# A change to a kernel

A Trainium2 kernel in raw Bass. Each change is traced through the code before it is run; then its result is given, and at the end why.

## The inputs

From the reference program:

~~~python
kernel_name = 'mk_adaln_attn_ffn_d1_seqx_r4_bd2cd5'
~~~

The reference program's inputs, by name, type and shape:

~~~text
x: float32 [16, 256, 256]
itok_B_0_8: int32 [16]
itok_B_0_15: int32 [16]
L0_cond_W1: float32 [10, 256, 64]
L0_cond_b1: float32 [10, 64]
L0_cond_W2: float32 [10, 64, 256]
L0_cond_b2: float32 [10, 256]
L0_cond_gamma: float32 [10, 256]
L0_cond_beta: float32 [10, 256]
L0_attn_segment_pos: int32 [2, 512]
L0_attn_Wq: float32 [256, 256]
L0_attn_Wk: float32 [16, 256]
L0_attn_Wv: float32 [16, 256]
L0_attn_Wf: float32 [256, 256]
L0_attn_bf: float32 [256]
L0_cond2_fc1_w: float32 [1024, 256]
L0_cond2_fc1_b: float32 [1024]
L0_cond2_fc2_w: float32 [192, 1024]
L0_cond2_fc2_b: float32 [192]
L0_cond2_experts_w: float32 [16, 64, 1024]
L0_cond2_experts_b: float32 [16, 64]
L0_ffn_w1_w: float32 [1024, 256]
L0_ffn_w1_s: float32 [1024]
L0_ffn_w2_w: float32 [1024, 256]
L0_ffn_w2_s: float32 [1024]
L0_ffn_h1_w: float32 [1024, 1024]
L0_ffn_h1_s: float32 [1024]
L0_ffn_h2_w: float32 [1024, 1024]
L0_ffn_h2_s: float32 [1024]
L0_ffn_w3_w: float32 [256, 1024]
L0_ffn_w3_s: float32 [256]
~~~

## The kernel

This version passes the check below. Parts that the changes do not touch are left out, as marked.

~~~python
from contextlib import ExitStack
import numpy as np
import concourse.bass as bass
from concourse import mybir
F32 = mybir.dt.float32
F32R = mybir.dt.float32r
BF16 = mybir.dt.bfloat16
I32 = mybir.dt.int32
U32 = mybir.dt.uint32
ALU = mybir.AluOpType
ACT = mybir.ActivationFunctionType
AX = mybir.AxisListType
P = 128
B, T, D = 16, 256, 256
KD = D // P
NT = T // P
TOK = B * T
L, A = 10, 64
NH, HD = 16, 16
NP = NH // 2
SLOT = 64
MAX_ROW = 3 * HD
HID = 1024
KH = HID // P
E, PART = 16, 64
SHARED = D - PART
EPS = 1e-5
QSCALE = HD ** -0.5
HEAD = 1
HEAD_STARTED = "xa_split expert_split y_ready yc_split out_ready unit_mm prod_ready act_ready y_stored x1_stored x1_out c_act out_stored".split()
TW = 512
TILES = TOK // TW
BT = TW // T
# ... lines 34 to 36 left out
H2_AT = H1_AT + KH * HID
W3_AT = H2_AT + KH * HID
FFN_COLS = W3_AT + KH * D
LATE = (2, 5)
C_UNITS = 4 * KH + KD
FILLS = 6
UNITS = 2 * FILLS
SHARE = FFN_COLS // B
CHECK = FFN_COLS // TILES
def max_fill(f):
    return (0, 4 * f, 4) if f < 2 else (1, 2 * (f - 2), 2)
def score_fill(f):
    if f in LATE:
        return 4 * LATE.index(f), 4, P, P
    return 2 * [0, 1, None, 2, 3][f], 2, 0, 0
def build(nc, x_t, x_tok, lang, expert, cond_w1, cond_w2, cond_vec, w_qv, w_k, w_f, b_f, ident_d, mask_d, key_row_d,
          fc1_w, fc1_b, fc2_w, fc2_b, exp_w, exp_b, ffn_d, ffn_s, out_t):
    ctx = ExitStack()
    with ctx:
        def sb(name, shape, dt=F32, where=ctx):
            return where.enter_context(nc.sbuf_tensor(name, shape, dt))
        def sem(name):
            return ctx.enter_context(nc.semaphore(name))
        banks = [ctx.enter_context(nc.psum_tensor(f"bank{i}", [P, 512], F32)) for i in range(8)]
        ring, side, max_bank, score_bank = banks[0:2], banks[2:4], banks[4:6], banks[6:8]
        ffn_scratch = nc.dram_tensor("ffn_scratch", (P, FFN_COLS), F32).ap()
        x1_scratch = nc.dram_tensor("x1_scratch", (P, KD, TOK), F32).ap()
        y_scratch = nc.dram_tensor("y_scratch", (P, KD, TOK), F32).ap()
# ... lines 65 to 89 left out
                yc_loaded yc_hi yc_split resid2_loaded sil_ready prod_ready c_mm c_act c_hi c_ready
                out_ready out_stored""".split():
            s[name] = sem(name)
        early = ExitStack()
        fc1_hi = sb("fc1_hi", [P, KD, HID], F32R, early)
        fc1_lo = sb("fc1_lo", [P, KD, HID], F32R, early)
        one = ExitStack()
        xt = sb("xt", [P, KD, T], F32, one)
        xtok = sb("xtok", [P, NT, D], F32, one)
        w1c = sb("w1c", [P, KD, A], F32, one)
        w2c = sb("w2c", [A + 1, D], F32, one)
        vec = sb("vec", [P, 5], F32, one)
        wqv = sb("wqv", [P, KD, D + HD], F32, one)
        wk = sb("wk", [P, KD, P], F32, one)
        wf = sb("wf", [P, KD, D], F32, one)
        bf = sb("bf", [P, KD], F32, one)
        ident = sb("ident", [P, P], F32, one)
        ident_b = sb("ident_b", [P, P], BF16, one)
        mask = sb("mask", [P, 4, P], BF16, one)
        key_row = sb("key_row", [P, 1], F32, one)
        h_t = sb("h_t", [A + 1, T], F32, one)
        u = sb("u", [P, NT, D], F32, one)
        stats = sb("stats", [P, NT, 6], F32, one)
        moments = sb("moments", [P, NT, 2], F32, one)
        veps = sb("veps", [P, NT], F32, one)
        half = sb("half", [P, NT], F32, one)
        rstd = sb("rstd", [P, NT], F32, one)
        norm = sb("norm", [P, NT, D], F32, one)
        norm_t = sb("norm_t", [P, KD, T], F32, one)
        q_parts = sb("q_parts", [P, NT, NH, SLOT], F32, one)
        q_t = [sb(f"q_t{i}", [P, NP, T], F32R, one) for i in range(2)]
        keys = [sb(f"keys{i}", [P, T], F32R, one) for i in range(2)]
        values = [sb(f"values{i}", [P, NT, 32], F32, one) for i in range(2)]
        keys_new = sb("keys_new", [P, T], F32R, one)
        values_new = sb("values_new", [P, NT, 32], F32, one)
        pv = sb("pv", [P, 4, T], F32, one)
        neg_max = sb("neg_max", [P, NT, NP, 2], F32, one)
        m2 = sb("m2", [P, NT, 2, 2, NP], F32, one)
        m_t = sb("m_t", [4 * NP, T], F32R, one)
        p0 = sb("p0", [P, 4, 2, 2, T], F32, one)
        p1 = sb("p1", [P, 2, 2, 4, P], F32, one)
# ... lines 131 to 137 left out
        two = ExitStack()
# ... lines 139 to 160 left out
        block = ctx.enter_context(nc.Block())
        def is_first(n):
            return isinstance(n, int) and n == 0
        def all_iterations(eng, iteration):
            iteration(-1, 1, True, True, False, False)
            iteration(0, 0, True, True, True, False)
            with eng.Fori(0, (B - 4) // 2) as pair:
                for step in (1, 2):
                    iteration(2 * pair + step, step % 2, True, True, True, True)
            iteration(B - 3, 1, True, True, True, True)
            iteration(B - 2, 0, False, True, True, True)
            iteration(B - 1, 1, False, False, True, True)
        def settle(eng, name):
            eng.sem_inc(s[name], 1)
        @block.sync
        def _(sp):
            def load_front(n):
                l = sp.value_load(lang[0:1, bass.ds(n, 1)], min_val=0, max_val=L - 1)
                if not is_first(n):
                    sp.wait_ge(s["adapted_mm"], n)
                sp.dma_start(xt[:, :, :], x_t[:, :, bass.ds(n * T, T)]).then_inc(s["front_loaded"], 16)
                sp.dma_start(w1c[:, :, :], cond_w1[bass.ds(l, 1)].rearrange("a p k h -> p (a k) h")).then_inc(s["front_loaded"], 16)
                sp.dma_start(w2c[:, :], cond_w2[bass.ds(l, 1)].rearrange("a p h -> p (a h)")).then_inc(s["front_loaded"], 16)
                if not is_first(n):
                    sp.wait_ge(s["u_out"], n)
                    sp.wait_ge(s["norm_t_out"], n)
                    settle(sp, "sp_settled")
                sp.dma_start(xtok[:, :, :], x_tok[bass.ds(n, 1)].rearrange("a p t d -> p (a t) d")).then_inc(s["front_loaded"], 16)
                sp.dma_start(vec[:, :], cond_vec[bass.ds(l, 1)].rearrange("a p c -> p (a c)")).then_inc(s["front_loaded"], 16)
            def load_resid(b):
                if not is_first(b):
                    sp.wait_ge(s["x1_out"], HEAD + KD * b)
                sp.dma_start(resid[:, :, :], x_t[:, :, bass.ds(b * T, T)]).then_inc(s["resid_loaded"], 16)
            def move_maxima(n, odd):
                sp.wait_ge(s["max_t_out"], n + 1)
                settle(sp, "sp_settled")
                for par in range(2):
                    for part in range(2):
                        row, at = SLOT * par + MAX_ROW + part, (2 * par + part) * NP
                        sp.dma_start(q_t[odd][row:row + 1, :, :].bitcast(F32), m_t[at:at + NP, :].bitcast(F32)).then_inc(s["maxima_moved"], 16)
            def store_x1(b):
                sp.wait_ge(s["x1_out"], HEAD + KD * (b + 1))
                sp.dma_start(x1_scratch[:, :, bass.ds(b * T, T)], x1[:, :, :]).then_inc(s["x1_stored"], 16)
            def store_ffn(b):
                cols = bass.ds(b * SHARE, SHARE)
                sp.dma_start(ffn_scratch[:, cols], ffn_d[:, cols]).then_inc(s["ffn_copied"], 16)
            def load_ffn(b):
                cols = bass.ds(b * SHARE, SHARE)
                sp.wait_ge(s["ffn_copied"], 16 * (b + 1))
                settle(sp, "sp_settled")
                sp.dma_start(ffn_w[:, cols].bitcast(F32), ffn_scratch[:, cols]).then_inc(s["ffn_loaded"], 16)
# ... lines 212 to 216 left out
            sp.dma_start(bf[:, :], b_f).then_inc(s["const_loaded"], 16)
            sp.dma_start(mask[:, :, :], mask_d).then_inc(s["const_loaded"], 16)
            sp.dma_start(key_row[:, :], key_row_d).then_inc(s["const_loaded"], 16)
            load_resid(0)
            sp.dma_start(fc1_raw[:, :], fc1_w[:, 0]).then_inc(s["raw_loaded"], 16)
# ... lines 222 to 258 left out
            def load_expert(t):
                for j in range(BT):
                    e = sp.value_load(expert[0:1, bass.ds(t * BT + j, 1)], min_val=0, max_val=E - 1)
                    sp.dma_start(exp_raw[:, j], exp_w[bass.ds(e, 1)].rearrange("a p k h -> p (a k) h")).then_inc(s["expert_loaded"], 16)
                    sp.dma_start(fc2_bias[SHARED - P:P, 1 + j:2 + j], exp_b[bass.ds(e, 1)].rearrange("a p o -> p (a o)")).then_inc(s["bias_loaded"], 16)
            sp.dma_start(fc2_bias[:, 0:1], fc2_b[0]).then_inc(s["bias_loaded"], 16)
            for j in range(BT):
                sp.dma_start(fc2_bias[0:SHARED - P, 1 + j:2 + j], fc2_b[1, 0:SHARED - P]).then_inc(s["bias_loaded"], 16)
            def load_x(t):
                sp.wait_ge(s["xa_split"], HEAD + t)
                sp.dma_start(xa[:, :, :], x1_scratch[:, :, bass.ds(t * TW, TW)]).then_inc(s["xa_loaded"], 16)
            def cond2_tile(t, more):
                if not is_first(t):
# ... lines 272 to 281 left out
                sp.wait_ge(s["y_ready"], HEAD + (1 + BT) * (t + 1))
                sp.dma_start(y_scratch[:, :, bass.ds(t * TW, TW)], y[:, :, :]).then_inc(s["y_stored"], 16)
            with sp.Fori(0, TILES - 1) as t:
                cond2_tile(t, True)
# ... lines 286 to 288 left out
            def load_y(t):
                sp.wait_ge(s["yc_split"], HEAD + t)
                sp.dma_start(yc[:, :, :], y_scratch[:, :, bass.ds(t * TW, TW)]).then_inc(s["yc_loaded"], 16)
            def ffn_tile(t, more):
                if not is_first(t):
                    sp.wait_ge(s["out_ready"], HEAD + KD * t)
                sp.dma_start(resid2[:, :, :], x1_scratch[:, :, bass.ds(t * TW, TW)]).then_inc(s["resid2_loaded"], 16)
                if more:
                    load_y(t + 1)
                sp.wait_ge(s["out_ready"], HEAD + KD * (t + 1))
                sp.dma_start(out_t[:, :, bass.ds(t * TW, TW)], outs[:, :, :]).then_inc(s["out_stored"], 16)
            with sp.Fori(0, TILES - 1) as t:
                ffn_tile(t, True)
            ffn_tile(TILES - 1, False)
            sp.wait_ge(s["out_stored"], HEAD + 16 * TILES)
        @block.gpsimd
        def _(pool):
            for name in HEAD_STARTED:
                pool.sem_inc(s[name], HEAD)
            nc.gpsimd.memset(q_parts[:, :, :, :], 0.0).then_inc(s["const_made"], 1)
            nc.gpsimd.memset(half[:, :], -0.5).then_inc(s["const_made"], 1)
            nc.gpsimd.memset(values_new[:, :, :], 0.0).then_inc(s["const_made"], 1)
            pool.wait_ge(s["const_made"], 3)
            nc.gpsimd.memset(values_new[:, :, HD:HD + 1], 1.0).then_inc(s["const_made"], 1)
            nc.gpsimd.memset(ones[:, :], 1.0).then_inc(s["const_made"], 1)
            pool.wait_ge(s["const_loaded"], 112)
            nc.gpsimd.tensor_copy(ident_b[:, :], ident[:, :]).then_inc(s["ident_made"], 1)
            def rstd_of(n):
                pool.wait_ge(s["veps_ready"], n + 1)
                if isinstance(n, int) and n == 0:
                    pool.wait_ge(s["const_made"], 5)
                nc.gpsimd.tensor_tensor(rstd[:, :], veps[:, :], half[:, :], ALU.pow).then_inc(s["rstd_ready"], 1)
            def high_again(n, t):
                pool.wait_ge(s["q_hi"], NT * n + t + 1)
                settle(pool, "pool_settled")
                nc.gpsimd.tensor_copy(q_parts[:, t, :, 2 * HD:3 * HD], q_parts[:, t, :, 0:HD]).then_inc(s["q_again"], 1)
            def move_keys(n, odd, late):
                pool.wait_ge(s["keys_low"], n + 1)
                pool.wait_ge(s["keys_out"], n + 1)
                if late:
                    pool.wait_ge(s["score_mm"], UNITS * (n - 1))
                settle(pool, "pool_settled")
                nc.gpsimd.tensor_copy(keys[odd][:, :], keys_new[:, :].bitcast(F32)).then_inc(s["keys_moved"], 1)
            def move_values(n, odd, late):
                pool.wait_ge(s["qv_out"], NT * (n + 1))
                if late:
                    pool.wait_ge(s["late_mm"], n - 1)
                settle(pool, "pool_settled")
                nc.gpsimd.tensor_copy(values[odd][:, :, :], values_new[:, :, :]).then_inc(s["values_moved"], 1)
            def causal(b, f):
                pool.wait_ge(s["exp_done"], UNITS * b + 2 * f + 2)
                settle(pool, "pool_settled")
                first = score_fill(f)[0]
                v = p1[:, first // 4] if f in LATE else p0[:, first // 2]
                v = v.rearrange("p a c t -> p (a c) t")[:, :, 0:P]
                nc.gpsimd.affine_select(out=v, in_=v, compare_op=ALU.is_ge, fill=0.0, base=0,
                                        pattern=[[0, v.shape[1]], [1, P]], channel_multiplier=-1).then_inc(s["masked"], 1)
            def iteration(b, odd, front, maxima, softmax, tail):
# ... lines 347 to 369 left out
            all_iterations(pool, iteration)
            pool.wait_ge(s["masked"], FILLS * B)
            pool.sem_inc(s["phase1_over"], 1)
            pool.wait_ge(s["phase1_over"], 4)
            pool.wait_ge(s["x1_stored"], HEAD + 16 * B)
            nc.gpsimd.memset(bits[:, :], 0.0).then_inc(s["bits_step"], 1)
            with pool.Fori(0, TILES) as t:
                pool.wait_ge(s["expert_loaded"], 16 * BT * (t + 1))
                pool.wait_ge(s["unit_mm"], HEAD + (KH + KD) * t)
                settle(pool, "pool_settled")
                for j in range(BT):
                    nc.gpsimd.tensor_copy(fc2b_hi[:, :, j, SHARED - P:P], exp_raw[:, j]).then_inc(s["expert_hi"], 1)
                pool.wait_ge(s["expert_hi"], BT * (t + 1))
                for j in range(BT):
                    nc.gpsimd.tensor_tensor(fc2b_lo[:, :, j, SHARED - P:P], exp_raw[:, j], fc2b_hi[:, :, j, SHARED - P:P].bitcast(F32), ALU.subtract).then_inc(s["expert_split"], 1)
            pool.wait_ge(s["expert_split"], HEAD + BT * TILES)
            pool.sem_inc(s["phase2_over"], 1)
        @block.scalar
        def _(act):
            def hidden(n):
                act.wait_ge(s["hidden_mm"], n + 1)
                nc.scalar.activation(h_t[0:A, :], side[0][0:A, 0:T], ACT.Relu, bias=vec[0:A, 4:5]).then_inc(s["hidden_out"], 1)
            def affine(n):
                act.wait_ge(s["norm_t_mm"], n + 1)
                for k in range(KD):
                    last = nc.scalar.activation(norm_t[:, k, :], side[0][:, k * T:(k + 1) * T], ACT.Identity,
                                                bias=vec[:, 2 + k:3 + k], scale=vec[:, k:k + 1])
                last.then_inc(s["norm_t_out"], 1)
            def queries_out(n, odd, t, j):
                act.wait_ge(s["q_t_mm"], 4 * n + 2 * t + j + 1)
                nc.scalar.activation(q_t[odd][:, 4 * j:4 * (j + 1), t * P:(t + 1) * P], ring[j][:, :].rearrange("p (c t) -> p c t", c=4),
                                     ACT.Copy).then_inc(s["q_t_out"], 1)
            def exponential(b, u):
                act.wait_ge(s["score_mm"], UNITS * b + u + 1)
                f, par = u // 2, u % 2
                first = score_fill(f)[0]
                dst = p1[:, first // 4, par] if f in LATE else p0[:, first // 2, par]
                nc.scalar.activation(dst.rearrange("p c t -> p (c t)"), score_bank[par][:, :], ACT.Exp).then_inc(s["exp_done"], 1)
            def products_out(b, late):
                act.wait_ge(s["late_mm" if late else "early_mm"], b + 1)
                g = 2 if late else 0
                nc.scalar.activation(pv[:, g:g + 2, :], ring[0 if late else 1][:, :].rearrange("p (g t) -> p g t", g=2),
                                     ACT.Copy).then_inc(s["late_out" if late else "early_out"], 1)
            def attention_out(b):
                act.wait_ge(s["att_t_mm"], b + 1)
                nc.scalar.activation(att_t[:, :, :], side[1][:, :].rearrange("p (k t) -> p k t", k=KD), ACT.Copy).then_inc(s["att_t_out"], 1)
            def maxima_out(n):
                act.wait_ge(s["max_t_mm"], n + 1)
                if not is_first(n):
                    act.wait_ge(s["maxima_moved"], 64 * n)
                nc.scalar.activation(m_t[:, :], max_bank[1][0:4 * NP, 0:T], ACT.Copy).then_inc(s["max_t_out"], 1)
            def iteration(b, odd, front, maxima, softmax, tail):
                if maxima:
# ... lines 423 to 445 left out
                if maxima:
                    maxima_out(b + 1)
            act.wait_ge(s["front_loaded"], 80)
            hidden(0)
            affine(0)
# ... lines 451 to 483 left out
        def _(dve):
            def add_adapted(n):
                dve.wait_ge(s["adapted_mm"], n + 1)
                nc.vector.tensor_tensor(u[:, :, :], side[1][:, :].rearrange("p (t d) -> p t d", t=NT), xtok[:, :, :], ALU.add).then_inc(s["u_out"], 1)
                dve.wait_ge(s["u_out"], n + 1)
                for t in range(NT):
                    nc.vector.bn_stats(stats[:, t, :], u[:, t, :]).then_inc(s["stats_ready"], 1)
                dve.wait_ge(s["stats_ready"], NT * (n + 1))
                settle(dve, "dve_settled")
                for t in range(NT):
                    nc.vector.bn_aggr(moments[:, t, :], stats[:, t, :]).then_inc(s["moments_ready"], 1)
                dve.wait_ge(s["moments_ready"], NT * (n + 1))
                nc.vector.tensor_scalar(veps[:, :], moments[:, :, 1], EPS, None, ALU.add).then_inc(s["veps_ready"], 1)
            def normalise(n):
                dve.wait_ge(s["rstd_ready"], n + 1)
                for t in range(NT):
                    nc.vector.tensor_scalar(norm[:, t, :], u[:, t, :], moments[:, t, 0:1], rstd[:, t:t + 1],
                                            ALU.subtract, ALU.mult).then_inc(s["norm_ready"], 1)
            def keys_of(n):
                dve.wait_ge(s["keys_mm"], n + 1)
                if not is_first(n):
                    dve.wait_ge(s["keys_moved"], n)
                src = side[0]
                nc.vector.tensor_scalar(keys_new[:, :], src[:, 0:T], key_row[:, :], None, ALU.add).then_inc(s["keys_hi"], 1)
                dve.wait_ge(s["keys_hi"], n + 1)
                nc.vector.tensor_tensor(keys_new[32:64, :], src[32:64, 0:T], keys_new[32:64, :].bitcast(F32), ALU.subtract).then_inc(s["keys_low"], 1)
                nc.vector.tensor_tensor(keys_new[96:128, :], src[96:128, 0:T], keys_new[96:128, :].bitcast(F32), ALU.subtract).then_inc(s["keys_out"], 1)
            def queries_of(n, t):
                dve.wait_ge(s["qv_mm"], NT * n + t + 1)
                if not is_first(n):
                    dve.wait_ge(s["values_moved"], n)
                src = max_bank[0] if t else side[1]
                q = src[:, 0:D].rearrange("p (h c) -> p h c", h=NH)
                nc.vector.tensor_scalar(q_parts[:, t, :, 0:HD].bitcast(F32R), q, QSCALE, None, ALU.mult).then_inc(s["q_hi"], 1)
                dve.wait_ge(s["q_hi"], NT * n + t + 1)
                nc.vector.scalar_tensor_tensor(out=q_parts[:, t, :, HD:2 * HD].bitcast(F32R), in0=q, scalar=QSCALE, in1=q_parts[:, t, :, 0:HD],
                                               op0=ALU.mult, op1=ALU.subtract).then_inc(s["q_low"], 1)
                nc.vector.tensor_copy(values_new[:, t, 0:HD], src[:, D:D + HD]).then_inc(s["qv_out"], 1)
            def maximum(n, u):
                dve.wait_ge(s["max_mm"], UNITS * n + u + 1)
                t, first, pairs = max_fill(u // 2)
                nc.vector.tensor_reduce(neg_max[:, t, first:first + pairs, u % 2],
                                        max_bank[u % 2][:, :].rearrange("p (c k) -> p c k", c=pairs),
                                        AX.X, ALU.max, negate=True).then_inc(s["max_out"], 1)
            def split_fc1(k):
                dve.wait_ge(s["raw_loaded"], 48 + 16 * k)
                nc.vector.tensor_copy(fc1_hi[:, k, :], fc1_raw[:, :]).then_inc(s["fc1_hi_made"], 1)
                dve.wait_ge(s["fc1_hi_made"], k + 1)
                nc.vector.tensor_tensor(fc1_lo[:, k, :], fc1_raw[:, :], fc1_hi[:, k, :].bitcast(F32), ALU.subtract).then_inc(s["fc1_split"], 1)
            def split_maxima(b):
                dve.wait_ge(s["max_out"], UNITS * (b + 1))
                nm = neg_max[:, :, :, :].rearrange("p t c a -> p t a c")
                nc.vector.tensor_copy(m2[:, :, :, 0, :].bitcast(F32R), nm).then_inc(s["m2_hi"], 1)
                dve.wait_ge(s["m2_hi"], b + 1)
                nc.vector.tensor_tensor(m2[:, :, :, 1, :].bitcast(F32R), nm, m2[:, :, :, 0, :], ALU.subtract).then_inc(s["m2_ready"], 1)
            def attention(b, t):
                dve.wait_ge(s["pv_t_mm"], NT * b + t + 1)
                o = side[t][:, :].rearrange("p (h c) -> p h c", h=NH)
                nc.vector.reciprocal(recip[:, t, :], o[:, :, HD]).then_inc(s["recip_done"], 1)
                dve.wait_ge(s["recip_done"], NT * b + t + 1)
                nc.vector.tensor_tensor(att[:, t, :].rearrange("p (h c) -> p h c", h=NH), o[:, :, 0:HD],
                                        recip[:, t, :].rearrange("p (h c) -> p h c", c=1).broadcast_to([P, NH, HD]), ALU.mult).then_inc(s["att_out"], 1)
            def add_residual(b):
                dve.wait_ge(s["resid_loaded"], 16 * (b + 1))
                dve.wait_ge(s["x1_stored"], HEAD + 16 * b)
                dve.wait_ge(s["proj_mm"], b + 1)
                for m in range(KD):
                    nc.vector.scalar_tensor_tensor(out=x1[:, m, :], in0=side[0][:, m * T:(m + 1) * T], scalar=bf[:, m:m + 1], in1=resid[:, m, :],
                                                   op0=ALU.add, op1=ALU.add).then_inc(s["x1_out"], 1)
            def iteration(b, odd, front, maxima, softmax, tail):
                if not maxima:
# ... lines 555 to 586 left out
                if front:
                    queries_of(b + 2, 1)
            def split_x(t):
                dve.wait_ge(s["xa_loaded"], 16 * (t + 1))
                if not is_first(t):
                    dve.wait_ge(s["unit_mm"], HEAD + (KH + KD) * (t - 1) + KH)
                nc.vector.tensor_copy(xa_hi[:, :, :], xa[:, :, :]).then_inc(s["xa_hi"], 1)
                dve.wait_ge(s["xa_hi"], t + 1)
                nc.vector.tensor_tensor(xa_lo[:, :, :], xa[:, :, :], xa_hi[:, :, :].bitcast(F32), ALU.subtract).then_inc(s["xa_split"], 1)
            nc.vector.memset(h_t[A:A + 1, :], 1.0).then_inc(s["row_made"], 1)
            dve.wait_ge(s["front_loaded"], 80)
            add_adapted(0)
            normalise(0)
            dve.wait_ge(s["const_made"], 5)
            dve.wait_ge(s["const_loaded"], 112)
            keys_of(0)
            queries_of(0, 0)
            queries_of(0, 1)
            all_iterations(dve, iteration)
            split_fc1(1)
            split_x(0)
            attention(B - 1, 0)
            attention(B - 1, 1)
# ... lines 610 to 615 left out
            def split_y(t):
                dve.wait_ge(s["yc_loaded"], 16 * (t + 1))
                if is_first(t):
                    dve.wait_ge(s["unit_mm"], HEAD + (KH + KD) * (TILES - 1) + KH)
                else:
                    dve.wait_ge(s["c_mm"], C_UNITS * (t - 1) + 2 * KH)
                nc.vector.tensor_copy(yc_hi[:, :, :], yc[:, :, :]).then_inc(s["yc_hi"], 1)
                dve.wait_ge(s["yc_hi"], t + 1)
                nc.vector.tensor_tensor(yc_lo[:, :, :], yc[:, :, :], yc_hi[:, :, :].bitcast(F32), ALU.subtract).then_inc(s["yc_split"], 1)
            def or_bits(t):
                dve.wait_ge(s["bits_step"], t + 1)
                nc.vector.tensor_tensor(bits[:, :], bits[:, :], ffn_w[:, bass.ds(t * CHECK, CHECK)].bitcast(U32), ALU.bitwise_or).then_inc(s["bits_step"], 1)
            def split_fc2b():
                for j in range(BT):
                    nc.vector.tensor_copy(fc2b_hi[:, :, j, 0:SHARED - P], fc2_raw[:, :, P:SHARED]).then_inc(s["fc2_hi_made"], 1)
                dve.wait_ge(s["fc2_hi_made"], 1 + BT)
                for j in range(BT):
                    nc.vector.tensor_tensor(fc2b_lo[:, :, j, 0:SHARED - P], fc2_raw[:, :, P:SHARED], fc2b_hi[:, :, j, 0:SHARED - P].bitcast(F32),
                                            ALU.subtract).then_inc(s["fc2_split"], 1)
            def cond2_tile(t, more):
# ... lines 636 to 647 left out
                else:
                    split_y(0)
                    dve.wait_ge(s["bits_step"], TILES + 1)
                    nc.vector.tensor_scalar(bits[:, :], bits[:, :], 0xFFF, None, ALU.bitwise_and).then_inc(s["bits_step"], 1)
                    dve.wait_ge(s["bits_step"], TILES + 2)
                    nc.vector.tensor_reduce(bits_top[:, :], bits[:, :], AX.X, ALU.max).then_inc(s["bits_step"], 1)
# ... lines 654 to 658 left out
                dve.wait_ge(s["unit_mm"], HEAD + (KH + KD) * t + KH + 1)
                nc.vector.tensor_scalar(y[:, 0, :], banks[6][:, :], fc2_bias[:, 0:1], None, ALU.add).then_inc(s["y_ready"], 1)
                dve.wait_ge(s["unit_mm"], HEAD + (KH + KD) * t + KH + 2)
                for j in range(BT):
                    nc.vector.tensor_scalar(y[:, 1, j * T:(j + 1) * T], banks[7][:, j * T:(j + 1) * T], fc2_bias[:, 1 + j:2 + j], None, ALU.add).then_inc(s["y_ready"], 1)
            def split_fc2a():
                dve.wait_ge(s["fc2_loaded"], 16)
                nc.vector.tensor_copy(fc2a_hi[:, :, :], fc2_raw[:, :, 0:P]).then_inc(s["fc2_hi_made"], 1)
                dve.wait_ge(s["fc2_hi_made"], 1)
                nc.vector.tensor_tensor(fc2a_lo[:, :, :], fc2_raw[:, :, 0:P], fc2a_hi[:, :, :].bitcast(F32), ALU.subtract).then_inc(s["fc2_split"], 1)
# ... lines 669 to 678 left out
            dve.wait_ge(s["phase2_over"], 4)
            def split(dst_hi, dst_lo, src, done):
                nc.vector.tensor_copy(dst_hi, src).then_inc(s["c_hi"], 1)
                dve.wait_ge(s["c_hi"], done + 1)
                nc.vector.tensor_tensor(dst_lo, src, dst_hi.bitcast(F32), ALU.subtract).then_inc(s["c_ready"], 1)
            def ffn_tile(t, more):
                for m in range(KH):
# ... lines 686 to 689 left out
                    nc.vector.scalar_tensor_tensor(out=h_raw[:, m % 2, :], in0=banks[(2 * m + 1) % 8][:, :], scalar=SC_W2[:, m:m + 1],
                                                   in1=sil[:, m % 2, :], op0=ALU.mult, op1=ALU.mult).then_inc(s["prod_ready"], 1)
                    dve.wait_ge(s["prod_ready"], HEAD + KH * t + m + 1)
                    split(h_hi[0][:, m, :], h_lo[0][:, m, :], h_raw[:, m % 2, :], 3 * KH * t + m)
# ... lines 694 to 699 left out
                dve.wait_ge(s["resid2_loaded"], 16 * (t + 1))
                if not is_first(t):
                    dve.wait_ge(s["out_stored"], HEAD + 16 * t)
                for m in range(KD):
                    dve.wait_ge(s["c_mm"], C_UNITS * t + 4 * KH + m + 1)
                    nc.vector.scalar_tensor_tensor(out=outs[:, m, :], in0=banks[6 + m][:, :], scalar=SC_W3[:, m:m + 1], in1=resid2[:, m, :],
                                                   op0=ALU.mult, op1=ALU.add).then_inc(s["out_ready"], 1)
            with dve.Fori(0, TILES - 1) as t:
                ffn_tile(t, True)
            ffn_tile(TILES - 1, False)
        @block.tensor
        def _(pe):
            mm = nc.tensor.matmul
            def half_rows(par):
                return slice(SLOT * par, SLOT * (par + 1))
            def adapter_in(n, tail):
                pe.wait_ge(s["front_loaded"], 80 * (n + 1))
                if not is_first(n):
                    pe.wait_ge(s["keys_out"], n)
                    if tail:
                        pe.wait_ge(s["x1_out"], HEAD + KD * (n - 3))
                for k in range(KD):
                    last = mm(side[0][0:A, 0:T], w1c[:, k, :], xt[:, k, :], start=k == 0, stop=k == KD - 1)
                last.then_inc(s["hidden_mm"], 1)
            def adapter_out(n):
                pe.wait_ge(s["hidden_out"], n + 1)
                if not is_first(n):
                    pe.wait_ge(s["qv_out"], NT * (n - 1) + 1)
                for t in range(NT):
                    last = mm(side[1][:, t * D:(t + 1) * D], h_t[:, t * P:(t + 1) * P], w2c[:, :], start=True, stop=True)
                last.then_inc(s["adapted_mm"], 1)
            def norm_transposed(n, tail):
                pe.wait_ge(s["norm_ready"], NT * (n + 1))
                if tail:
                    pe.wait_ge(s["att_out"], NT * (n - 3) + 1)
                for k in range(KD):
                    for t in range(NT):
                        last = nc.tensor.transpose(side[0][:, k * T + t * P:k * T + (t + 1) * P], norm[:, t, k * P:(k + 1) * P], ident[:, :])
                last.then_inc(s["norm_t_mm"], 1)
            def project_keys(n):
                pe.wait_ge(s["norm_t_out"], n + 1)
                for k in range(KD):
                    last = mm(side[0][:, 0:T], wk[:, k, :], norm_t[:, k, :], start=k == 0, stop=k == KD - 1)
                last.then_inc(s["keys_mm"], 1)
            def project_queries(n, t, tail):
                if t == 0:
                    if tail:
                        pe.wait_ge(s["att_t_out"], n - 2)
                elif not is_first(n):
                    pe.wait_ge(s["max_out"], UNITS * n)
                dst = max_bank[0] if t else side[1]
                for k in range(KD):
                    last = mm(dst[:, 0:D + HD], norm_t[:, k, t * P:(t + 1) * P], wqv[:, k, :], start=k == 0, stop=k == KD - 1)
                last.then_inc(s["qv_mm"], 1)
# ... lines 754 to 759 left out
                elif tail and (t, j) == (1, 0):
                    pe.wait_ge(s["late_out"], n - 1)
                elif t == 1:
                    pe.wait_ge(s["q_t_out"], 4 * n + j + 1)
                for c in range(4):
                    pair = 4 * j + c
                    last = nc.tensor.transpose(ring[j][:, c * P:(c + 1) * P], q_parts[:, t, 2 * pair:2 * pair + 2, :], ident[:, :])
                last.then_inc(s["q_t_mm"], 1)
            def max_scores(n, odd, u):
                t, first, pairs = max_fill(u // 2)
                par = u % 2
                if par == 0:
                    pe.wait_ge(s["q_t_out"], 4 * n + 2 * t + first // 4 + 1)
                if u == 0:
                    pe.wait_ge(s["keys_moved"], n + 1)
                    pe.wait_ge(s["qv_out"], NT * (n + 1))
                elif u == 1 and not is_first(n):
                    pe.wait_ge(s["max_t_out"], n)
                elif u >= 2:
                    pe.wait_ge(s["max_out"], UNITS * n + u - 1)
                keys_seen = P * (t + 1)
                r = half_rows(par)
                for c in range(pairs):
                    mm(max_bank[par][:, c * keys_seen:(c + 1) * keys_seen], q_t[odd][r, first + c, t * P:(t + 1) * P], keys[odd][r, 0:keys_seen],
                       start=c == 0, stop=False)
                diag = max_bank[par][:, :].rearrange("p (h k) -> p h k", h=pairs)[:, :, keys_seen - P:keys_seen]
                mm(diag, ident_b[:, :], mask[:, 0:pairs, :], start=False, stop=True).then_inc(s["max_mm"], 1)
            def maxima_transposed(n):
                pe.wait_ge(s["m2_ready"], n + 1)
                for t in range(NT):
                    last = nc.tensor.transpose(max_bank[1][0:4 * NP, t * P:(t + 1) * P], m2[:, t].rearrange("p a i c -> p (a i c)"), ident[:, :])
                last.then_inc(s["max_t_mm"], 1)
            def scores(b, odd, u):
                if u == 0:
                    pe.wait_ge(s["maxima_moved"], 64 * (b + 1))
                if u >= 2 or not is_first(b):
                    pe.wait_ge(s["exp_done"], UNITS * b + u - 1)
                first, pairs, k0, q0 = score_fill(u // 2)
                par = u % 2
                r = half_rows(par)
                mm(score_bank[par][:, :].rearrange("p (c t) -> p c t", c=pairs), keys[odd][r, k0:k0 + P], q_t[odd][r, first:first + pairs, q0:T],
                   start=True, stop=True).then_inc(s["score_mm"], 1)
            def products(b, odd, late, maxima):
                pe.wait_ge(s["masked"], FILLS * b + (6 if late else 3))
                if late and maxima:
                    pe.wait_ge(s["q_t_out"], 4 * (b + 2) + 1)
                elif late:
                    pe.wait_ge(s["late_out"], b)
                elif maxima:
                    pe.wait_ge(s["q_t_out"], 4 * (b + 2))
                else:
                    pe.wait_ge(s["early_out"], b)
                if not late:
                    pe.wait_ge(s["values_moved"], b + 1)
                dst = ring[0 if late else 1]
                for g in (2, 3) if late else (0, 1):
                    at = (g % 2) * T
                    for key_tile in range(NT):
                        for j in range(4):
                            c, par = j // 2, j % 2
                            rows = slice(32 * j, 32 * (j + 1))
                            if key_tile == 0:
                                last = mm(dst[rows, at:at + T], values[odd][:, 0, :], p0[:, g, par, c, :], start=True, stop=False)
                            else:
                                last = mm(dst[rows, at + P:at + T], values[odd][:, 1, :], p1[:, g // 2, par, 2 * (g % 2) + c, :],
                                          start=False, stop=True)
                last.then_inc(s["late_mm" if late else "early_mm"], 1)
            def products_transposed(b, t, front):
                if t == 0:
# ... lines 829 to 842 left out
            def attention_transposed(b):
                pe.wait_ge(s["att_out"], NT * (b + 1))
                for k in range(KD):
                    for t in range(NT):
                        last = nc.tensor.transpose(side[1][:, k * T + t * P:k * T + (t + 1) * P], att[:, t, k * P:(k + 1) * P], ident[:, :])
                last.then_inc(s["att_t_mm"], 1)
            def project_out(b, front):
                pe.wait_ge(s["att_t_out"], b + 1)
                if front:
                    pe.wait_ge(s["keys_out"], b + 4)
                for m in range(KD):
                    for k in range(KD):
                        last = mm(side[0][:, m * T:(m + 1) * T], wf[:, k, m * P:(m + 1) * P], att_t[:, k, :], start=k == 0, stop=k == KD - 1)
                last.then_inc(s["proj_mm"], 1)
# ... lines 857 to 924 left out
                if tail:
                    project_out(b - 1, front)
                if softmax:
                    scores(b, odd, 10)
                    scores(b, odd, 11)
                if maxima:
                    maxima_transposed(b + 1)
                if front:
                    project_queries(b + 2, 1, tail)
            pe.wait_ge(s["row_made"], 1)
            adapter_in(0, False)
            adapter_out(0)
            pe.wait_ge(s["const_loaded"], 112)
            pe.wait_ge(s["const_made"], 5)
            pe.wait_ge(s["ident_made"], 1)
            norm_transposed(0, False)
            project_keys(0)
            project_queries(0, 0, False)
            project_queries(0, 1, False)
            all_iterations(pe, iteration)
            products(B - 1, 1, True, False)
            products_transposed(B - 1, 0, False)
            products_transposed(B - 1, 1, False)
            attention_transposed(B - 1)
            project_out(B - 1, False)
            pe.wait_ge(s["late_mm"], B)
            pe.wait_ge(s["proj_mm"], B)
# ... lines 952 to 979 left out
            pe.wait_ge(s["bits_max"], 1)
            mm(banks[2][0:1, 0:1], low_bits[:, :], ones[:, :], start=True, stop=True).then_inc(s["bits_summed"], 1)
            pe.wait_ge(s["flag_ready"], 1)
            pe.sem_inc(s["phase2_over"], 1)
            def ffn(dt):
                def w_at(at, k, width, m):
                    w = ffn_w[:, at + k * width + m * P:at + k * width + (m + 1) * P]
                    return w if dt is F32R else w.bitcast(dt)
                def v_at(v, k):
                    return v[:, k, :] if dt is F32R else v[:, k, :].bitcast(dt)
                def part(bank, at, width, m, hi, lo, tiles, k, ready):
                    if ready is not None and m == 0:
                        pe.wait_ge(s["c_ready"], ready + k + 1)
                    for i, v in enumerate((hi, lo)):
                        last = mm(bank, w_at(at, k, width, m), v_at(v, k), start=k == 0 and i == 0, stop=k == tiles - 1 and i == 1)
                    if k == tiles - 1:
                        last.then_inc(s["c_mm"], 1)
                def unit(bank, at, width, m, hi, lo, tiles, ready):
                    for k in range(tiles):
                        part(bank, at, width, m, hi, lo, tiles, k, ready)
# ... lines 1000 to 1032 left out
def tiles(a):
    a = np.ascontiguousarray(a)
    return np.ascontiguousarray(a.reshape(-1, P, a.shape[-1]).transpose(1, 0, 2))
def kernel(**inputs):
# ... lines 1037 to 1053 left out
    a["cond_vec"] = vec
    a["w_qv"] = tiles(np.concatenate([g["L0_attn_Wq"].T, g["L0_attn_Wv"].T], 1))
    wk = z((D, P), np.float32)
    for at in (0, 16, 32, 64, 80, 96):
        wk[:, at:at + HD] = g["L0_attn_Wk"].T
    a["w_k"] = tiles(wk)
    a["w_f"] = tiles(g["L0_attn_Wf"].T)
    a["b_f"] = g["L0_attn_bf"].reshape(KD, P).T
    a["ident_d"] = np.eye(P, dtype=np.float32)
    q, k = np.arange(P)[:, None, None], np.arange(P)[None, None, :]
    a["mask_d"] = np.broadcast_to(np.where(k > q, -1e30, 0.0), (P, 4, P)).astype(ml_dtypes.bfloat16)
    key_row = z((P, 1), np.float32)
    for par in range(2):
        key_row[SLOT * par + MAX_ROW:SLOT * par + MAX_ROW + 2] = -1.0
    a["key_row_d"] = key_row
    a["fc1_w"] = tiles(g["L0_cond2_fc1_w"].T)
    a["fc1_b"] = g["L0_cond2_fc1_b"].reshape(KH, P).T
    a["fc2_w"] = tiles(g["L0_cond2_fc2_w"].T)
    fc2_b = z((2, P, 1), np.float32)
    fc2_b.reshape(-1)[0:SHARED] = g["L0_cond2_fc2_b"]
    a["fc2_b"] = fc2_b
    a["exp_w"] = g["L0_cond2_experts_w"].reshape(E, PART, KH, P).transpose(0, 3, 2, 1)
    a["exp_b"] = g["L0_cond2_experts_b"].reshape(E, PART, 1)
    a["ffn_d"] = np.concatenate([tiles(g[f"L0_ffn_{n}_w"].T).reshape(P, -1) for n in ("w1", "w2", "h1", "h2", "w3")], 1)
    a["ffn_s"] = np.concatenate([g[f"L0_ffn_{n}_s"].reshape(-1, P).T for n in ("w1", "w2", "h1", "h2", "w3")], 1)
    nc = _bacc.Bacc("TRN2", target_bir_lowering=False, num_devices=1)
    arrays, args = {}, {}
    for name, v in a.items():
        v = np.ascontiguousarray(v)
        arrays[f"in_{name}"] = v
        args[name] = nc.dram_tensor(f"in_{name}", v.shape, mybir.dt.from_np(v.dtype), kind="ExternalInput").ap()
    out_t = nc.dram_tensor("out_t", (P, KD, TOK), F32, kind="ExternalOutput").ap()
# ... lines 1086 to 1090 left out
~~~

## The check

Each version is built for the chip and then run in the instruction-level simulator with its race detector on. The run must end, and the outputs must be finite and agree with the reference within bounds. A version can fail by a data race, a semaphore race, a deadlock, NaN or inf, wrong values, a read of memory that it has not written, or a refusal by the build. The simulator fills memory that was never written with NaN and refuses most reads of bytes that still belong to an earlier tile.

## Change 1, to the kernel above

~~~diff
--- before.py
+++ after.py
@@ -43,8 +43,8 @@
 UNITS = 2 * FILLS
 SHARE = FFN_COLS // B
 CHECK = FFN_COLS // TILES
-def max_fill(f):
-    return (0, 4 * f, 4) if f < 2 else (1, 2 * (f - 2), 2)
+def max_unit(u):
+    return (0, 2 * u, 2) if u < 4 else (1, u - 4, 1)
 def score_fill(f):
     if f in LATE:
         return 4 * LATE.index(f), 4, P, P
@@ -96,7 +96,7 @@
         one = ExitStack()
         xt = sb("xt", [P, KD, T], F32, one)
         xtok = sb("xtok", [P, NT, D], F32, one)
-        w1c = sb("w1c", [P, KD, A], F32, one)
+        w1c = sb("w1c", [P, KD, P], F32, one)
         w2c = sb("w2c", [A + 1, D], F32, one)
         vec = sb("vec", [P, 5], F32, one)
         wqv = sb("wqv", [P, KD, D + HD], F32, one)
@@ -106,7 +106,7 @@
         ident = sb("ident", [P, P], F32, one)
         ident_b = sb("ident_b", [P, P], BF16, one)
         mask = sb("mask", [P, 4, P], BF16, one)
-        key_row = sb("key_row", [P, 1], F32, one)
+        key_row = sb("key_row", [P, 3], F32, one)
         h_t = sb("h_t", [A + 1, T], F32, one)
         u = sb("u", [P, NT, D], F32, one)
         stats = sb("stats", [P, NT, 6], F32, one)
@@ -118,7 +118,7 @@
         norm_t = sb("norm_t", [P, KD, T], F32, one)
         q_parts = sb("q_parts", [P, NT, NH, SLOT], F32, one)
         q_t = [sb(f"q_t{i}", [P, NP, T], F32R, one) for i in range(2)]
-        keys = [sb(f"keys{i}", [P, T], F32R, one) for i in range(2)]
+        keys = [sb(f"keys{i}", [P, 2, T], F32R, one) for i in range(2)]
         values = [sb(f"values{i}", [P, NT, 32], F32, one) for i in range(2)]
         keys_new = sb("keys_new", [P, T], F32R, one)
         values_new = sb("values_new", [P, NT, 32], F32, one)
@@ -179,7 +179,9 @@
                 if not is_first(n):
                     sp.wait_ge(s["adapted_mm"], n)
                 sp.dma_start(xt[:, :, :], x_t[:, :, bass.ds(n * T, T)]).then_inc(s["front_loaded"], 16)
-                sp.dma_start(w1c[:, :, :], cond_w1[bass.ds(l, 1)].rearrange("a p k h -> p (a k) h")).then_inc(s["front_loaded"], 16)
+                if is_first(n):
+                    sp.wait_ge(s["row_made"], 2)
+                sp.dma_start(w1c[:, :, 0:A], cond_w1[bass.ds(l, 1)].rearrange("a p k h -> p (a k) h")).then_inc(s["front_loaded"], 16)
                 sp.dma_start(w2c[:, :], cond_w2[bass.ds(l, 1)].rearrange("a p h -> p (a h)")).then_inc(s["front_loaded"], 16)
                 if not is_first(n):
                     sp.wait_ge(s["u_out"], n)
@@ -328,7 +330,9 @@
                 if late:
                     pool.wait_ge(s["score_mm"], UNITS * (n - 1))
                 settle(pool, "pool_settled")
-                nc.gpsimd.tensor_copy(keys[odd][:, :], keys_new[:, :].bitcast(F32)).then_inc(s["keys_moved"], 1)
+                for par in range(2):
+                    nc.gpsimd.tensor_scalar(keys[odd][:, par, :], keys_new[:, :].bitcast(F32), key_row[:, 1 + par:2 + par], None,
+                                            ALU.mult).then_inc(s["keys_moved"], 1)
             def move_values(n, odd, late):
                 pool.wait_ge(s["qv_out"], NT * (n + 1))
                 if late:
@@ -502,9 +506,9 @@
             def keys_of(n):
                 dve.wait_ge(s["keys_mm"], n + 1)
                 if not is_first(n):
-                    dve.wait_ge(s["keys_moved"], n)
+                    dve.wait_ge(s["keys_moved"], 2 * n)
                 src = side[0]
-                nc.vector.tensor_scalar(keys_new[:, :], src[:, 0:T], key_row[:, :], None, ALU.add).then_inc(s["keys_hi"], 1)
+                nc.vector.tensor_scalar(keys_new[:, :], src[:, 0:T], key_row[:, 0:1], None, ALU.add).then_inc(s["keys_hi"], 1)
                 dve.wait_ge(s["keys_hi"], n + 1)
                 nc.vector.tensor_tensor(keys_new[32:64, :], src[32:64, 0:T], keys_new[32:64, :].bitcast(F32), ALU.subtract).then_inc(s["keys_low"], 1)
                 nc.vector.tensor_tensor(keys_new[96:128, :], src[96:128, 0:T], keys_new[96:128, :].bitcast(F32), ALU.subtract).then_inc(s["keys_out"], 1)
@@ -521,9 +525,9 @@
                 nc.vector.tensor_copy(values_new[:, t, 0:HD], src[:, D:D + HD]).then_inc(s["qv_out"], 1)
             def maximum(n, u):
                 dve.wait_ge(s["max_mm"], UNITS * n + u + 1)
-                t, first, pairs = max_fill(u // 2)
-                nc.vector.tensor_reduce(neg_max[:, t, first:first + pairs, u % 2],
-                                        max_bank[u % 2][:, :].rearrange("p (c k) -> p c k", c=pairs),
+                t, first, pairs = max_unit(u)
+                nc.vector.tensor_reduce(neg_max[:, t, first:first + pairs, :].rearrange("p c a -> p (c a)"),
+                                        max_bank[u % 2][:, :].rearrange("p (c k) -> p c k", c=2 * pairs),
                                         AX.X, ALU.max, negate=True).then_inc(s["max_out"], 1)
             def split_fc1(k):
                 dve.wait_ge(s["raw_loaded"], 48 + 16 * k)
@@ -593,6 +597,7 @@
                 nc.vector.tensor_copy(xa_hi[:, :, :], xa[:, :, :]).then_inc(s["xa_hi"], 1)
                 dve.wait_ge(s["xa_hi"], t + 1)
                 nc.vector.tensor_tensor(xa_lo[:, :, :], xa[:, :, :], xa_hi[:, :, :].bitcast(F32), ALU.subtract).then_inc(s["xa_split"], 1)
+            nc.vector.memset(w1c[:, :, :], 0.0).then_inc(s["row_made"], 1)
             nc.vector.memset(h_t[A:A + 1, :], 1.0).then_inc(s["row_made"], 1)
             dve.wait_ge(s["front_loaded"], 80)
             add_adapted(0)
@@ -710,8 +715,6 @@
         @block.tensor
         def _(pe):
             mm = nc.tensor.matmul
-            def half_rows(par):
-                return slice(SLOT * par, SLOT * (par + 1))
             def adapter_in(n, tail):
                 pe.wait_ge(s["front_loaded"], 80 * (n + 1))
                 if not is_first(n):
@@ -719,7 +722,7 @@
                     if tail:
                         pe.wait_ge(s["x1_out"], HEAD + KD * (n - 3))
                 for k in range(KD):
-                    last = mm(side[0][0:A, 0:T], w1c[:, k, :], xt[:, k, :], start=k == 0, stop=k == KD - 1)
+                    last = mm(side[0][:, 0:T], w1c[:, k, :], xt[:, k, :], start=k == 0, stop=k == KD - 1)
                 last.then_inc(s["hidden_mm"], 1)
             def adapter_out(n):
                 pe.wait_ge(s["hidden_out"], n + 1)
@@ -766,24 +769,23 @@
                     last = nc.tensor.transpose(ring[j][:, c * P:(c + 1) * P], q_parts[:, t, 2 * pair:2 * pair + 2, :], ident[:, :])
                 last.then_inc(s["q_t_mm"], 1)
             def max_scores(n, odd, u):
-                t, first, pairs = max_fill(u // 2)
-                par = u % 2
-                if par == 0:
+                t, first, pairs = max_unit(u)
+                dst = max_bank[u % 2]
+                if first % 4 == 0:
                     pe.wait_ge(s["q_t_out"], 4 * n + 2 * t + first // 4 + 1)
                 if u == 0:
-                    pe.wait_ge(s["keys_moved"], n + 1)
+                    pe.wait_ge(s["keys_moved"], 2 * (n + 1))
                     pe.wait_ge(s["qv_out"], NT * (n + 1))
                 elif u == 1 and not is_first(n):
                     pe.wait_ge(s["max_t_out"], n)
                 elif u >= 2:
                     pe.wait_ge(s["max_out"], UNITS * n + u - 1)
-                keys_seen = P * (t + 1)
-                r = half_rows(par)
+                seen = P * (t + 1)
                 for c in range(pairs):
-                    mm(max_bank[par][:, c * keys_seen:(c + 1) * keys_seen], q_t[odd][r, first + c, t * P:(t + 1) * P], keys[odd][r, 0:keys_seen],
-                       start=c == 0, stop=False)
-                diag = max_bank[par][:, :].rearrange("p (h k) -> p h k", h=pairs)[:, :, keys_seen - P:keys_seen]
-                mm(diag, ident_b[:, :], mask[:, 0:pairs, :], start=False, stop=True).then_inc(s["max_mm"], 1)
+                    mm(dst[:, 2 * c * seen:2 * (c + 1) * seen].rearrange("p (a k) -> p a k", a=2), q_t[odd][:, first + c, t * P:(t + 1) * P],
+                       keys[odd][:, :, 0:seen], start=c == 0, stop=False)
+                diag = dst[:, :].rearrange("p (h k) -> p h k", k=seen)[:, :, seen - P:seen]
+                mm(diag, ident_b[:, :], mask[:, 0:2 * pairs, :], start=False, stop=True).then_inc(s["max_mm"], 1)
             def maxima_transposed(n):
                 pe.wait_ge(s["m2_ready"], n + 1)
                 for t in range(NT):
@@ -796,8 +798,7 @@
                     pe.wait_ge(s["exp_done"], UNITS * b + u - 1)
                 first, pairs, k0, q0 = score_fill(u // 2)
                 par = u % 2
-                r = half_rows(par)
-                mm(score_bank[par][:, :].rearrange("p (c t) -> p c t", c=pairs), keys[odd][r, k0:k0 + P], q_t[odd][r, first:first + pairs, q0:T],
+                mm(score_bank[par][:, :].rearrange("p (c t) -> p c t", c=pairs), keys[odd][:, par, k0:k0 + P], q_t[odd][:, first:first + pairs, q0:T],
                    start=True, stop=True).then_inc(s["score_mm"], 1)
             def products(b, odd, late, maxima):
                 pe.wait_ge(s["masked"], FILLS * b + (6 if late else 3))
@@ -931,7 +932,7 @@
                     maxima_transposed(b + 1)
                 if front:
                     project_queries(b + 2, 1, tail)
-            pe.wait_ge(s["row_made"], 1)
+            pe.wait_ge(s["row_made"], 2)
             adapter_in(0, False)
             adapter_out(0)
             pe.wait_ge(s["const_loaded"], 112)
@@ -1062,9 +1063,10 @@
     a["ident_d"] = np.eye(P, dtype=np.float32)
     q, k = np.arange(P)[:, None, None], np.arange(P)[None, None, :]
     a["mask_d"] = np.broadcast_to(np.where(k > q, -1e30, 0.0), (P, 4, P)).astype(ml_dtypes.bfloat16)
-    key_row = z((P, 1), np.float32)
+    key_row = z((P, 3), np.float32)
     for par in range(2):
-        key_row[SLOT * par + MAX_ROW:SLOT * par + MAX_ROW + 2] = -1.0
+        key_row[SLOT * par + MAX_ROW:SLOT * par + MAX_ROW + 2, 0] = -1.0
+        key_row[SLOT * par:SLOT * (par + 1), 1 + par] = 1.0
     a["key_row_d"] = key_row
     a["fc1_w"] = tiles(g["L0_cond2_fc1_w"].T)
     a["fc1_b"] = g["L0_cond2_fc1_b"].reshape(KH, P).T
~~~

### Trace

1. Hunks in order.
 - `max_fill(f)` becomes `max_unit(u)`: tile, first pair, pair count.
 - `w1c` grows from [P,KD,64] to [P,KD,128]. `key_row` grows to [P,3]. Each `keys` buffer grows to [P,2,T].
 - `load_front`: for n=0, SP waits `row_made` 2, then the DMA fills `w1c[:, :, 0:A]`.
 - `move_keys`: two Pool `tensor_scalar` multiplies, two `keys_moved` increments.
 - `keys_of`: waits 2n, uses column 0 of `key_row`.
 - `maximum`: reduces 2*pairs blocks into `neg_max`.
 - DVE prologue: memset of `w1c`, a second `row_made` increment.
 - PE: `half_rows` is removed. `adapter_in` writes `side[0][:, 0:T]` on 128 partitions. `max_scores` and `scores` contract 128 rows. The `row_made` wait becomes 2.
 - Host: `key_row` has columns 1 and 2 as half masks.

2. `max_unit` by hand. u=0..3 gives t=0, first 0,2,4,6, two pairs. u=4..11 gives t=1, first 0..7, one pair. That is 4+8=12=UNITS, and every (t, pair) appears once. Both heads of a pair sit in one unit, so all of `neg_max[:, t, 0:8, 0:2]` is written before `split_maxima` passes its `max_out` 12(b+1) wait.

3. Shapes in the bank. For t=0, seen=128, and c=0,1 write columns 0:256 and 256:512, viewed as [P,2,128]. The moving operand is `keys[odd][:, :, 0:128]`, [P,2,128]. For t=1, seen=256, and one matmul fills 512 columns with [P,2,256]. All fit one 2 KiB bank. The mask matmul sees h=4 blocks of 128 with `mask[:, 0:4, :]`, or h=2 blocks of 256, columns 128:256, with `mask[:, 0:2, :]`. The block order is (c, a), and the reduce output is flattened "(c a)", so blocks and slots agree.

4. Does `start=c == 0` damage the second pair? The Trainium skill's PSUM page says that a first matmul clears the bits of the whole bank over the written quadrants, and that a later one without the flag overwrites where the bit is clear. At u=0 the c=1 matmul therefore overwrites stale data, and the mask matmul then adds everywhere it lands. The sums are right.

5. Is `q_t` ready? `first % 4 == 0` holds at u=0,2,4,8, with `q_t_out` waits of 4n+1, 4n+2, 4n+3, 4n+4. u=1 uses pairs 2,3 (group j=0), u=3 uses 6,7 (j=1), u=5..7 use 1..3, and u=9..11 use 5..7. Each lies under an earlier wait on the same PE queue. The old code first took these waits at the same four units, so no new circular order with ACT arises from them.

6. Max-bank reuse. u=1 for n>0 waits `max_t_out` n. u>=2 waits `max_out` 12n+u-1, which at u=2 is unit 0 finished (12n+1) and at u=11 is unit 9 finished (12n+10). Bank u%2 is free each time. u=0 follows `qv_out` NT*(n+1), the last reader of `max_bank[0]`.

7. Does contracting 128 rows alter a score? `keys[odd][:, 0]` is `keys_new` times column 1, which is one on rows 0..63 and zero on 64..127; plane 1 is the reverse. Products from the other half are zero if both factors are finite. `keys_new` has all 128 rows written: `wk` columns 48..63 and 112..127 are zeros, so those rows come from `key_row` column 0. `queries_out` writes all 128 rows of `q_t` from transposed `q_parts`, which was memset before the head columns were filled. Nothing unwritten or infinite is multiplied by zero. Rows 48, 49, 112, 113 are zero in the maximum pass. For `scores`, `maxima_moved` 64(b+1) means four DMAs of 16 for each b, so the wider read sees all moved rows. The second pass multiplies them by 1, because the low step gives 0-(-1).

8. Could the maxima DMA land while `max_scores(n)` reads row 112? `move_maxima(n)` needs `max_t_out` n+1, behind `max_t_mm`, `m2_ready` and all 12 maxima. No.

9. Score operands: stationary `keys[odd][:, par, k0:k0+P]` is [128,128]. Moving is [P,2,256], or [P,4,128] for late fills, 512 columns. The result shape is unchanged, and `score_bank[par]` still waits on `exp_done` 12b+u-1.

10. `keys_moved` counts. After `move_keys(0)` it is 2. `max_scores(0)` waits 2, `keys_of(1)` waits 2. At n=7, `keys_of` waits 14 and `max_scores` 16. At n=15 they wait 30 and 32. The increments come only from Pool in order. Overwriting `keys[odd]` for n waits `score_mm` 12(n-1), meaning scores through n-2, which covers both planes.

11. Pool operands: SBUF only, an fp32 [P,1] scalar, an F32R output as before. The rounded value times 1.0 stays itself. Pool waited `const_loaded` 112 before its `ident_b` copy, so `key_row` is present. The two multiplies write disjoint planes and neither reads the other's output, so the GPSIMD page's warning about cores not synchronised between instructions does not bite.

12. `w1c`. DVE starts with two memsets and no prior wait, so `row_made` reaches 2. SP then starts the DMA; DVE's `front_loaded` 80 wait comes later, so there is no cycle. PE waits `row_made` 2 and `front_loaded` 80. Columns 64..127 keep zeros for every n, since only 0:A is loaded again, after `adapted_mm` n. The DMA shape [P,KD,64] matches its source.

13. Is `side[0]` free in partitions 64..127 when `adapter_in(n)` writes it? The last key read there is the `keys_new[96:128]` subtraction, which increments `keys_out`; `adapter_in` waits `keys_out` n. `affine` finished before `project_keys` through `norm_t_out`. The residual read is behind `x1_out` HEAD+2(n-3): n=3 needs none, n=4 needs batch 0, n=15 needs batches through 11, matching projections of the earlier iteration. `attention(b,0)` also reads `side[0]`. Its transposes must come after `adapter_in` in an iteration, because the old 0:64 write would meet the same quadrants 0 and 1. The order in `iteration` is left out. `hidden` still reads only 0:A.

14. Space: growth is 512 bytes for `w1c`, 2048 for `keys`, and a few for `key_row`. The total cannot be formed with allocations left out. Whether `two` overlays `one` in a way a shift disturbs is also unseen: `split_x(0)` runs before `phase1_over`, and where `xa_hi` lives is not printed.

15. Other users of `max_fill`, `half_rows` or `keys_moved` could only stand in omitted lines; every printed user is converted.

16. No fault follows from the printed lines. The riskiest new access is the full-height write of `side[0]` in `adapter_in`, closed by `pe.wait_ge(s["keys_out"], n)` together with the `x1_out` wait. The residual doubt is the unseen allocation layout. The forecast is a pass.

Verdict before the run: it passes the check (chance of passing: 85 in 100).

### Result

The version passed the check. It also gave the right result on a Trainium2 chip.

## Why change 1 passed

A near version failed with a data race:

~~~text
RaceCondition: Serialization hazard (Pool instruction with Q7 core 0 reading SBUF partitions 64-79 then Pool instruction with Q7 core 4 reading SBUF partitions 64-79): the earlier instruction is Pool instruction #16 and engine Pool is only synchronized with Pool instructions through #14 when the current instruction issues; two Q7 cores both reading, or both writing, the same 16 SBUF partitions at the same time can corrupt data and hang the Pool engine (seen on trn2 hardware). Make the Pool engine wait for the earlier instruction's completion before it issues the current one.
Earlier instruction:
[cut]
~~~

From that version to this one (the hunks that bear on the fault; 5 others are left out):

~~~diff
--- before.py
+++ after.py
@@ -107,5 +107,5 @@
         ident_b = sb("ident_b", [P, P], BF16, one)
         mask = sb("mask", [P, 4, P], BF16, one)
-        key_row = sb("key_row", [P, 1], F32, one)
+        key_row = sb("key_row", [P, 3], F32, one)
         h_t = sb("h_t", [A + 1, T], F32, one)
         u = sb("u", [P, NT, D], F32, one)
@@ -334,6 +332,6 @@
                 settle(pool, "pool_settled")
                 for par in range(2):
-                    r = slice(SLOT * par, SLOT * (par + 1))
-                    nc.gpsimd.tensor_copy(keys[odd][r, par, :], keys_new[r, :].bitcast(F32)).then_inc(s["keys_moved"], 1)
+                    nc.gpsimd.tensor_scalar(keys[odd][:, par, :], keys_new[:, :].bitcast(F32), key_row[:, 1 + par:2 + par], None,
+                                            ALU.mult).then_inc(s["keys_moved"], 1)
             def move_values(n, odd, late):
                 pool.wait_ge(s["qv_out"], NT * (n + 1))
@@ -1066,7 +1064,8 @@
     q, k = np.arange(P)[:, None, None], np.arange(P)[None, None, :]
     a["mask_d"] = np.broadcast_to(np.where(k > q, -1e30, 0.0), (P, 4, P)).astype(ml_dtypes.bfloat16)
-    key_row = z((P, 1), np.float32)
+    key_row = z((P, 3), np.float32)
     for par in range(2):
-        key_row[SLOT * par + MAX_ROW:SLOT * par + MAX_ROW + 2] = -1.0
+        key_row[SLOT * par + MAX_ROW:SLOT * par + MAX_ROW + 2, 0] = -1.0
+        key_row[SLOT * par:SLOT * (par + 1), 1 + par] = 1.0
     a["key_row_d"] = key_row
     a["fc1_w"] = tiles(g["L0_cond2_fc1_w"].T)
~~~

The place most easily broken is `move_keys`, where Pool now issues two instructions back to back with no wait between them. They are clear of this hazard because every operand starts at partition 0: `keys_new[:, :]` is read whole and multiplied by `key_row[:, 1 + par:2 + par]`, a column of ones and zeros. Partitions 64-79 therefore belong to core 4 in both instructions and in any neighbour that starts at 0.

The near version copied halves, `keys_new[r, :]` into `keys[odd][r, par, :]` with `r = slice(SLOT * par, SLOT * (par + 1))`. For par = 1 the operand starts at partition 64, so core 0 reads 64-79. A following Pool instruction that starts at 0 reads 64-79 with core 4. The message reports exactly this: #16 with core 0, then core 4, with Pool synchronised only through #14. The likely pair is the par = 1 copy and the next full-height Pool instruction; the message as printed does not name it, and the order in `iteration` is left out.

The deciding rule comes from the message: with two Q7 cores both reading, or both writing, the same 16 partitions, Pool must wait for the earlier instruction's completion before it issues the later one. The original kernel's `keys[odd][:, :]` copy also started at 0. The zero halves come from the multiply, so every row of both planes is written before the 128-row matmuls.

The trace in hindsight. The forecast was right. Step 7 decided the arithmetic: finite operands, zeroed halves, rows 48, 49, 112 and 113. Steps 2, 6 and 10 recount correctly: 12 units, `max_out` 12n+1 at u=2 and 12n+10 at u=11, `keys_moved` waits 30 and 32 at n=15.

Step 11 reached the right place, but closed it on disjoint planes and no read of the other's output. The near version's two copies met both conditions too, and it raced. What closes it, together with those two conditions, is that every operand of both multiplies starts at partition 0.

Step 13 rested on the left-out order in `iteration`, step 14 on left-out allocations, step 15 on left-out users. The pass settles these doubts for the run made.

To carry over. When a Pool instruction is split into partition ranges, check for each range which core, counted from the operand's start partition, touches each group of 16 partitions, and compare it with the Pool instructions before and after it where Pool is not synchronized with the earlier one's completion when the later one issues, even when they share only reads.
